# Mixture-of-experts layers interleaved with top-k gated self-attention and cross-attention

A Trainium2 kernel in raw Bass, and a series of changes to it. Each change is traced through the code, then its result is given.

The residual stream `x` stays in SBUF while six stages run over it: `m0a`, `a0`, `m0b`, `m1a`, `a1` and `m1b`. Each compute engine runs its own stream through `run_all`; the `Moe` stages go over four chunks of 16 units, `Sparse` over eight batches of eight steps, and `Cross` over four chunks of 16 heads. Matmul results pass through eight PSUM banks, which ACT and DVE read, and Pool does part of the elementwise work that needs no PSUM. Semaphores made by `events` order the engines: every instruction that ends a task increments one, and `wait(e, ev, n)` holds an engine until n such increments have come. During a stage's last chunk or batch, `ahead` calls the next stage's `first`, so that its opening work is mixed into the units of the stage that is ending.

## The inputs

The reference program's inputs, by name, type and shape:

~~~text
L0_attn_x: float32 [8, 256, 128]
L0_attn_Wq: float32 [128, 128]
L0_attn_bq: float32 [128]
L0_attn_Wk: float32 [128, 128]
L0_attn_bk: float32 [128]
L0_attn_Wv: float32 [128, 128]
L0_attn_bv: float32 [128]
L0_attn_Wo: float32 [128, 128]
L0_attn_bo: float32 [128]
L0_attn_Wd: float32 [64, 64]
L0_attn_bd: float32 [64]
L0_attn_Wg: float32 [64, 128]
L0_attn_bg: float32 [64]
L0_attn_Wgp: float32 [128, 64]
L0_attn_bgp: float32 [128]
L0_ffn_gate_w: float32 [128, 8]
L0_ffn_dense_1_w: float32 [8, 512, 128]
L0_ffn_dense_1_b: float32 [8, 512]
L0_ffn_dense_2_w: float32 [8, 128, 256]
L0_ffn_dense_2_b: float32 [8, 128]
L1_attn_source_embedding: float32 [256, 128]
L1_attn_value_embedding: float32 [256, 128]
L1_attn_Wq: float32 [128, 1024]
L1_attn_bq: float32 [1024]
L1_attn_Wk: float32 [128, 1024]
L1_attn_bk: float32 [1024]
L1_attn_Wv: float32 [128, 1024]
L1_attn_bv: float32 [1024]
L1_attn_Wo: float32 [1024, 128]
L1_attn_bo: float32 [128]
L1_attn_ln_g: float32 [128]
L1_attn_ln_b: float32 [128]
L1_ffn_W1: float32 [8, 256, 128]
L1_ffn_b1: float32 [8, 256]
L1_ffn_W2: float32 [8, 128, 256]
L1_ffn_b2: float32 [8, 128]
L1_ffn_Wg: float32 [8, 128]
L1_ffn_bg: float32 [8]
~~~

## The kernel

This version passes the check below. Parts that the changes do not touch are left out, as marked.

~~~python
from contextlib import ExitStack
import numpy as np
import concourse.bass as bass
from concourse import mybir
P = 128
F32 = mybir.dt.float32
BF16 = mybir.dt.bfloat16
U32 = mybir.dt.uint32
ALU = mybir.AluOpType
ACT = mybir.ActivationFunctionType
B, S, D = 8, 256, 128
T = B * S
NT = T // P
CT = 4
CN = CT * P
NC = NT // CT
E = 8
PARTS = 3
AHEAD = 2
ALPHA, LIMIT = 1.702, 9.0
LN_EPS, LN_EPS2 = 1e-5, 1e-12
H0, DH0 = 8, 16
TOPK = max(int(S * 0.1), 1)
ROUNDS = -(-TOPK // 8)
H1, DH1 = 16, 64
FB = H1 // 2
def fields(*sizes):
    at, out = 0, {}
    for name, n in sizes:
        out[name] = (at, at + n)
        at += n
    return out, at
# ... lines 33 to 41 left out
PKB, NB = fields(("identb", P), ("sel", E * P), ("blkT", FB // 2 * P))
class Chain:
    def __init__(self, eng, sem, base, met):
        self.eng, self.sem, self.base, self.n, self.met = eng, sem, base, 0, met
    def __call__(self, ins):
        self.n += 1
        ins.then_inc(self.sem, 1)
        alone(self.eng, self.sem, self.base + self.n, self.met)
def wait(eng, ev, n):
    if not isinstance(n, int) or n > 0:
        eng.wait_ge(ev, n + 1)
# ... lines 53 to 59 left out
def build(nc, packed, packed_b, x_in, out):
    ctx = ExitStack()
    with ctx:
        def sb(name, cols, dt=F32, rows=P):
            return ctx.enter_context(nc.sbuf_tensor(name, [rows, cols], dt))
        def sem(name):
            return ctx.enter_context(nc.semaphore(name))
        counted = []
        def events(stage, names):
            made = {n: sem(f"{stage}_{n}") for n in names}
            counted.extend(made.values())
            return made
        bank = [ctx.enter_context(nc.psum_tensor(f"bank{i}", [P, CN], F32)) for i in range(8)]
# ... lines 73 to 77 left out
        where.update({k: (pkb, a, b) for k, (a, b) in PKB.items()})
        def cst(name, a=0, b=None, rows=slice(0, P)):
            t, lo, hi = where[name]
            return t[rows, lo + a:hi if b is None else lo + b]
# ... lines 82 to 107 left out
        class Moe:
            def __init__(self, kind, x_ready, sems, before, taken_over=lambda which, e: None):
                self.x_ready = x_ready
                self.taken_over = taken_over
# ... lines 112 to 116 left out
            PREP_LINKS = 12
            BANK = [4, 5, 6] * 5 + [5]
            APART = [4, 2, 4] + [3] * 12 + [2]
            def dve_norm(self, e, c):
                g = self.base + c
                if isinstance(c, int) and c == 0:
# ... lines 123 to 131 left out
            def pool_rstd(self, e, c):
# ... lines 133 to 136 left out
                e.tensor_tensor(rstd[:, 0:CT], rstd[:, CT:2 * CT], mhalf[:, 0:CT], ALU.pow).then_inc(self.ev["rstd"], 1)
            def dve_xn(self, e, c):
                g = self.base + c
                wait(e, self.ev["rstd"], g + 1)
# ... lines 141 to 144 left out
                i.then_inc(self.ev["xn"], 1)
            def pe_T(self, e, c):
                g = self.base + c
                wait(e, self.ev["xn"], g + 1)
# ... lines 149 to 153 left out
            def act_xnT(self, e, c):
                g = self.base + c
                wait(e, self.ev["T"], g + 1)
                e.activation(xnT[:, bass.ds(c * CN, CN)], bank[0][:, :], ACT.Copy).then_inc(self.ev["xnT"], 1)
            def pe_LT(self, e, c):
                g = self.base + c
                wait(e, self.ev["xnT"], g + 1)
                e.matmul(bank[0][0:E, :], cst(self.k + "_gw"), xnT[:, bass.ds(c * CN, CN)],
                         start=True, stop=True).then_inc(self.ev["LT"], 1)
            def act_lgT(self, e, c):
                g = self.base + c
                wait(e, self.ev["LT"], g + 1)
                bias = cst(self.k + "_gb", rows=slice(0, E))
                e.activation(lgT[:, :], bank[0][0:E, :], ACT.Identity, bias=bias).then_inc(self.ev["lgT"], 1)
            def pe_LG(self, e, c):
                g = self.base + c
# ... lines 170 to 188 left out
            def act_th(self, e, c):
                g = self.base + c
                wait(e, self.ev["dif"], g + 1)
                e.activation(small["th"][:, :], small["dif"][:, :], ACT.Tanh, scale=0.5).then_inc(self.ev["th"], 1)
# ... lines 193 to 202 left out
                def bc(a):
                    return a.unsqueeze(2).to_broadcast([P, 2 * CT, E])
                def wide(a):
                    return a.rearrange("p (k e) -> p k e", e=E)
# ... lines 207 to 228 left out
            def act_cT(self, e, c):
                g = self.base + c
                wait(e, self.ev["CT"], g + 1)
                e.activation(combT[:, bass.ds(c * CN, CN)], bank[0][:, :].bitcast(BF16)[0:PARTS * E, 0:CN],
                             ACT.Copy).then_inc(self.ev["cT"], 1)
            HOOKS = dict(
# ... lines 235 to 238 left out
            def hooks(self, which, e, u, c, nxt):
                if nxt is None:
                    self.ahead(which, e, u)
                elif u in self.HOOKS[which]:
                    self.HOOKS[which][u](self, e, nxt)
            def first(self, which, e, pos):
                if pos in self.HOOKS[which]:
                    self.HOOKS[which][pos](self, e, 0)
            def before(self, c, u, k):
                return (self.base + c) * 2 * E + (u - k if u < AHEAD else max(u - k, 0))
            def pe_first(self, e, c, u):
                g = self.base + c
                if u == 0:
                    wait(e, self.ev["xnT"], g + 1)
                wait(e, self.ev["s2"] if self.glu else self.ev["sg"], self.before(c, u, (2 if self.glu else self.APART[u]) - 1))
                xc = xnT[:, bass.ds(c * CN, CN)]
                if self.glu:
                    if u % 4 == 0:
                        e.wait_ge(s_w[u // 4], 16)
                    for s in range(2):
                        w = (u % 4 * 2 + s) * P
                        i = e.matmul(bank[4 + 2 * s + u % 2][:, :], cst(f"m0_w1{u // 4}", w, w + P), xc, start=True, stop=True)
                else:
                    i = e.matmul(bank[self.BANK[u]][:, :], cst("m1_w1", u * P, u * P + P), xc, start=True, stop=True)
                i.then_inc(self.ev["h"], 1)
            def pe_comb(self, e, c, x_):
                if x_ == 0:
                    alone(e, self.ev["cT"], self.base + c + 1, s_const)
                alone(e, self.ev["s2"], self.before(c, 2 * x_, 2), s_const)
                e.matmul(bank[2 + x_ % 2][:, :], cst("sel", x_ * P, x_ * P + P, slice(0, PARTS * E)),
                         combT[:, bass.ds(c * CN, CN)], start=True, stop=True).then_inc(self.ev["cb"], 1)
            def pe_second(self, e, c, u):
                g = self.base + c
                if u == 0:
                    alone(e, self.ev["ye"], g, s_const)
                    for k in range(PARTS):
                        e.matmul(bank[1][:, :], b2p[self.k][:, k * D:k * D + D], combT[:, bass.ds(c * CN, CN)],
                                 start=k == 0, stop=False)
                wait(e, self.hbuf, g * 2 * E + u + 1)
                w2 = cst(f"m0_w2{u // 4}", u % 4 * D, u % 4 * D + D) if self.glu else cst("m1_w2", u * D, u * D + D)
                e.matmul(bank[1][:, :], w2, hb[:, (u % 4) * CN:(u % 4 + 1) * CN],
                         start=False, stop=u == 2 * E - 1).then_inc(self.ev["y"], 1)
            def act_unit(self, e, c, u):
                wait(e, self.ev["h"], (self.base + c) * 2 * E + u + 1)
                wait(e, self.ev["s2"], self.before(c, u, 1))
                o = sg[:, (u % 2) * CN:(u % 2 + 1) * CN]
                if self.glu:
                    i = e.activation(o, bank[4 + u % 2][:, :], ACT.Silu, bias=b1s[:, u:u + 1], scale=ALPHA)
                else:
                    i = e.activation(o, bank[self.BANK[u]][:, :], ACT.Relu, bias=cst("m1_b1", u, u + 1))
                i.then_inc(self.ev["sg"], 1)
            def dve_h(self, e, c, u, ahead=True):
                wait(e, self.ev["s2"], (self.base + c) * 2 * E + u + 1)
                wait(e, self.ev["y"], self.before(c, u, 3) if ahead else (self.base + c) * 2 * E)
                e.scalar_tensor_tensor(out=hb[:, (u % 4) * CN:(u % 4 + 1) * CN], in0=vb[:, (u % 2) * CN:(u % 2 + 1) * CN],
                                       scalar=1.0 - LIMIT, in1=s2b[:, (u % 2) * CN:(u % 2 + 1) * CN],
                                       op0=ALU.max, op1=ALU.mult).then_inc(self.hbuf, 1)
            def dve_unit(self, e, c, u, last):
                U, q = (self.base + c) * 2 * E, slice((u % 2) * CN, (u % 2 + 1) * CN)
                cb = bank[2 + u // 2 % 2][:, :]
                if self.glu:
                    wait(e, self.hbuf, self.before(c, u, 1))
                    wait(e, self.ev["h"], U + u + 1)
                    e.tensor_scalar(vb[:, q], bank[6 + u % 2][:, :], b1v[:, u:u + 1], LIMIT + 1.0, ALU.add, ALU.min)
                wait(e, self.ev["sg"], U + u + 1)
                if u % 2 == 0:
                    wait(e, self.ev["cb"], (self.base + c) * E + u // 2 + 1)
                if self.glu:
                    e.scalar_tensor_tensor(out=s2b[:, q], in0=sg[:, q], scalar=SILU_MAX, in1=cb,
                                           op0=ALU.min, op1=ALU.mult).then_inc(self.ev["s2"], 1)
                    if last is not None:
                        self.dve_h(e, *last)
                else:
                    wait(e, self.ev["y"], self.before(c, u, 3))
                    e.tensor_tensor(hb[:, (u % 4) * CN:(u % 4 + 1) * CN], sg[:, q], cb, ALU.mult).then_inc(self.ev["s2"], 1)
            def rotated(self, c, nxt):
                own = [(c, u) for u in range(AHEAD, 2 * E)]
                return own + ([(nxt, u) for u in range(AHEAD)] if nxt is not None else [None] * AHEAD)
            def start(self, which, e):
                for u in range(AHEAD):
                    if which == "pe":
                        self.pe_first(e, 0, u)
                        if u % 2 == 0:
                            self.pe_comb(e, 0, u // 2)
                    elif which == "act":
                        self.act_unit(e, 0, u)
                    elif which == "dve":
                        self.dve_unit(e, 0, u, (0, u - 1, False) if u else None)
# ... lines 327 to 354 left out
            def dve_chunk(self, e, c, nxt):
# ... lines 356 to 367 left out
                e.scalar_tensor_tensor(out=x[:, bass.ds(c * CN, CN)], in0=bank[0][:, :],
                                       scalar=0.5 / ALPHA if self.glu else 0.5, in1=x[:, bass.ds(c * CN, CN)],
                                       op0=ALU.mult, op1=ALU.add).then_inc(self.ev["x"], 1)
            def pool_chunk(self, e, c, nxt):
                for u in range(2 * E):
                    self.hooks("pool", e, u, c, nxt)
                    if nxt is None:
                        self.ahead("pool", e, u + 0.5)
            def run(self, which, e, start, ahead, bank0_free):
                self.ahead, self.bank0_free = ahead, bank0_free
                start(which, e)
                self.start(which, e)
                chunk = dict(pe=self.pe_chunk, act=self.act_chunk, dve=self.dve_chunk, pool=self.pool_chunk)[which]
                with e.Fori(0, NC - 1) as c:
                    chunk(e, c, c + 1)
                chunk(e, NC - 1, None)
        class Sparse:
            PAIRS = H0 // 2
            STEPS = 2 * PAIRS
            TK = 2 * (2 * ROUNDS - 1)
            SCALE = DH0 ** -0.5
            def __init__(self, name, x_ready):
                self.x_ready = x_ready
                self.ev = events(name, ("st", "mv", "ve", "rstd", "xn", "T", "xT", "q", "qe", "k", "ke", "V", "Ve", "th", "gs", "gp",
                          "gate", "S", "c", "tk", "nm", "e", "mk", "p", "PT", "pT", "PV", "den", "nrm", "aT", "aTe",
                          "ds", "mi", "mx", "o", "x"))
            def dve_norm(self, e, b, p):
                self.x_ready(e, b, p)
                for t in range(2):
# ... lines 397 to 402 left out
            def pool_rstd(self, e, b, p):
                alone(e, self.ev["mv"], b + 1, s_const)
                e.tensor_scalar(rstd[:, CT:CT + 2], mv[:, 1:4:2], LN_EPS, None, ALU.add).then_inc(self.ev["ve"], 1)
                wait(e, self.ev["ve"], b + 1)
                e.tensor_tensor(rstd[:, 0:2], rstd[:, CT:CT + 2], mhalf[:, 0:2], ALU.pow).then_inc(self.ev["rstd"], 1)
            def dve_xn(self, e, b, p):
                wait(e, self.ev["rstd"], b + 1)
                wait(e, self.ev["T"], b)
# ... lines 411 to 413 left out
                i.then_inc(self.ev["xn"], 1)
            def pe_T(self, e, b, p):
                wait(e, self.ev["xn"], b + 1)
                wait(e, self.ev["gate"], b)
# ... lines 418 to 420 left out
            def act_xT(self, e, b, p):
                wait(e, self.ev["T"], b + 1)
                e.activation(axT[:, :], bank[0][:, 0:S], ACT.Copy, accum_out=xsum[:, :]).then_inc(self.ev["xT"], 1)
            def pe_q(self, e, b, p):
                wait(e, self.ev["xT"], b + 1)
                for n in range(2):
                    i = e.matmul(bank[0][:, n * S:n * S + S], cst("a0_wq", n * P, n * P + P), axT[:, :], start=True, stop=True)
                i.then_inc(self.ev["q"], 1)
# ... lines 429 to 434 left out
            def pe_k(self, e, b, p):
                wait(e, self.ev["qe"], b + 1)
                for n in range(2):
                    i = e.matmul(bank[0][:, n * S:n * S + S], cst("a0_wk", n * P, n * P + P), axT[:, :], start=True, stop=True)
                i.then_inc(self.ev["k"], 1)
# ... lines 440 to 445 left out
            def pe_V(self, e, b, p):
                alone(e, self.ev["ke"], b + 1, s_const)
                for t in range(2):
                    e.matmul(bank[0][:, t * P:t * P + P], axT[:, t * P:t * P + P], cst("a0_wv"), start=True, stop=True)
                e.matmul(bank[0][0:64, S:S + 1], cst("a0_wg"), xsum[:, :], start=True, stop=True).then_inc(self.ev["V"], 1)
            def act_th(self, e, b, p):
                wait(e, self.ev["V"], b + 1)
                e.activation(gsm[:, 0:1], bank[0][0:64, S:S + 1], ACT.Tanh, bias=bgh[:, :], scale=0.5 / S).then_inc(self.ev["th"], 1)
# ... lines 454 to 461 left out
            def pe_gp(self, e, b, p):
                alone(e, self.ev["Ve"], b + 1, s_const)
                e.matmul(bank[0][:, 0:1], cst("a0_wgp", rows=slice(0, 64)), gsm[:, 1:2], start=True, stop=True).then_inc(self.ev["gp"], 1)
            def dve_gate(self, e, b, p):
                wait(e, self.ev["gp"], b + 1)
                g = gate[p]
                e.tensor_scalar(g[:, 0:1], bank[0][:, 0:1], cst("a0_bgp"), None, ALU.add).then_inc(self.ev["gs"], 1)
                wait(e, self.ev["gs"], b + 1)
                e.tensor_scalar(g[:, 1:2], g[:, 0:1], -1.0, 1.0, ALU.mult, ALU.add).then_inc(self.ev["gate"], 1)
            def pe_S(self, e, A, a):
                p, m = a // self.STEPS % 2, a % self.PAIRS
                if a % self.STEPS == 0:
                    wait(e, self.ev["ke"], self.batch(A, a) + 1)
                if not (isinstance(A, int) and A < 2):
                    wait(e, self.ev["c"], A - 1)
                qt = a // self.PAIRS % 2
                for n in range(2):
                    r = slice(32 * m, 32 * m + DH0)
                    i = e.matmul(bank[4 + a % 2][:, n * S:n * S + S], qT[p][r, n * S + qt * P:n * S + qt * P + P],
                                 kT[p][r, n * S:n * S + S], start=True, stop=True)
                i.then_inc(self.ev["S"], 1)
# ... lines 483 to 510 left out
            def pool_sel(self, e, A, a):
                m = m8s[:, (a % 2) * 16 * ROUNDS:(a % 2 + 1) * 16 * ROUNDS].rearrange("p (n k) -> p n k", n=2)
                alone(e, self.ev["tk"], A * self.TK + 2, s_const)
                if not (isinstance(A, int) and A < 2):
                    alone(e, self.ev["e"], A - 1, s_const)
                e.tensor_scalar(negm[:, (a % 2) * 2:(a % 2) * 2 + 2], m[:, :, 0], -self.SCALE, None, ALU.mult).then_inc(self.ev["nm"], 1)
                alone(e, self.ev["tk"], A * self.TK + self.TK, s_const)
                alone(e, self.ev["p"], A, s_const)
# ... lines 519 to 526 left out
                q = slice((a % 2) * 2 * S, (a % 2 + 1) * 2 * S)
                e.tensor_tensor(pS[:, q], msk[:, :], eS[:, q], ALU.mult).then_inc(self.ev["p"], 1)
            def act_e(self, e, A, a):
                wait(e, self.ev["nm"], A + 1)
# ... lines 531 to 550 left out
            def pe_PV(self, e, A, a):
                p, g, m = a // self.STEPS % 2, a // self.PAIRS % 2, a % self.PAIRS
                W = DH0 + 1
# ... lines 554 to 565 left out
            def dve_nrm(self, e, b, g):
                W = DH0 + 1
                o = bank[2 + g][:, 0:H0 * W].rearrange("p (h d) -> p h d", h=H0)
                wait(e, self.ev["PV"], b * self.STEPS + (g + 1) * self.PAIRS)
                if not (isinstance(b, int) and b == 0):
                    wait(e, self.ev["aT"], b)
                e.reciprocal(rden[:, :], o[:, :, DH0]).then_inc(self.ev["den"], 1)
                wait(e, self.ev["den"], 2 * b + g + 1)
                e.tensor_tensor(attn[:, g * P:g * P + P].rearrange("p (h d) -> p h d", h=H0), o[:, :, 0:DH0],
                                rden[:, :].unsqueeze(2).to_broadcast([P, H0, DH0]), ALU.mult).then_inc(self.ev["nrm"], 1)
            def pe_aT(self, e, b, p):
                wait(e, self.ev["nrm"], 2 * b + 2)
                wait(e, self.ev["x"], b)
# ... lines 579 to 581 left out
            def act_aT(self, e, b, p):
                wait(e, self.ev["aT"], b + 1)
                e.activation(aT[:, :], bank[1][:, 0:S], ACT.Copy).then_inc(self.ev["aTe"], 1)
            def pe_ds(self, e, b, p):
                wait(e, self.ev["aTe"], b + 1)
                e.matmul(bank[1][:, 0:S], cst("a0_wd"), aT[:, :], start=True, stop=True).then_inc(self.ev["ds"], 1)
            def dve_mix(self, e, b, p):
                wait(e, self.ev["ds"], b + 1)
                wait(e, self.ev["o"], b)
                e.tensor_scalar(mixt[:, :], bank[1][:, 0:S], cst("a0_bd"), gate[p][:, 0:1], ALU.add, ALU.mult).then_inc(self.ev["mi"], 1)
                wait(e, self.ev["mi"], b + 1)
                e.scalar_tensor_tensor(out=mix[:, :], in0=aT[:, :], scalar=gate[p][:, 1:2], in1=mixt[:, :],
                                       op0=ALU.mult, op1=ALU.add).then_inc(self.ev["mx"], 1)
            def pe_o(self, e, b, p):
                wait(e, self.ev["mx"], b + 1)
                for t in range(2):
                    e.matmul(bank[1][:, t * P:t * P + P], mix[:, t * P:t * P + P], cst("a0_wo"), start=True, stop=False)
                    i = e.matmul(bank[1][:, t * P:t * P + P], cst("ones", rows=slice(0, 1)), cst("a0_bo", rows=slice(0, 1)),
                                 start=False, stop=True)
                i.then_inc(self.ev["o"], 1)
            def dve_x(self, e, b, p):
                wait(e, self.ev["o"], b + 1)
                xb = x[:, bass.ds(b * S, S)]
                e.tensor_tensor(xb, bank[1][:, 0:S], xb, ALU.add).then_inc(self.ev["x"], 1)
            def batch(self, A, a):
                return A // self.STEPS if isinstance(A, int) else self.b_of(A, a)
            TASKS = dict(
                dve=((0, dve_norm, 1), (1, dve_xn, 1), (6, dve_Ve, 1), (6, dve_mix, -1), (7, dve_x, -1)),
                pool=((0, pool_rstd, 1),),
                pe=((1, pe_T, 1), (2, pe_q, 1), (3, pe_k, 1), (4, pe_V, 1), (6, pe_gp, 1),
                    (3, pe_aT, -1), (4, pe_ds, -1)),
                act=((1, act_xT, 1), (2, act_qe, 1), (3, act_ke, 1), (4, act_th, 1), (3, act_aT, -1)))
            def tasks(self, which, e, b, a, first, final):
                r, p = a % self.STEPS, a // self.STEPS % 2
                for at, task, to in self.TASKS[which]:
                    if at == r and not (to > 0 and final) and not (to < 0 and first):
                        task(self, e, b + to, (p + 1) % 2)
            def step(self, which, e, b, a, first=False, final=False):
                r = a % self.STEPS
                A = b * self.STEPS + r
                self.b_of = lambda A_, a_: b + (a_ // self.STEPS - a // self.STEPS)
                def at(n):
                    if first and r + n < 0 or final and r + n >= self.STEPS:
                        return None
                    return A + n, a + n
                def call(f, n):
                    if at(n) is not None:
                        f(e, *at(n))
                if which == "pe":
                    call(self.pe_S, 2)
                    if r == 6 and not first:
                        self.pe_o(e, b - 1, 0)
                    call(self.pe_PT, -1)
                    call(self.pe_PV, -2)
                elif which == "act":
                    call(self.act_e, 0)
                    call(self.act_c, 2)
                    call(self.act_pT, -1)
                elif which == "pool":
                    self.tasks(which, e, b, a, first, final)
                    call(self.pool_sel, 0)
                else:
                    if r == 0 and not first:
                        self.dve_gate(e, b, a // self.STEPS % 2)
                    if r == 3 and not first:
                        self.dve_nrm(e, b - 1, 1)
                    if r == 7:
                        self.dve_nrm(e, b, 0)
                    self.tasks(which, e, b, a, first, final)
                    call(self.dve_topk, 0)
                if which in ("pe", "act"):
                    self.tasks(which, e, b, a, first, final)
                if final:
                    self.ahead(which, e, 2 * r)
                    self.ahead(which, e, 2 * r + 1)
            def first(self, which, e, pos):
                if pos == 2:
                    e.wait_ge(s_const, 3)
                for r, task, to in self.TASKS[which]:
                    if to > 0 and pos == 2 * r + 1:
                        task(self, e, 0, 0)
                if which == "dve" and pos == 15:
                    self.dve_gate(e, 0, 0)
            def run(self, which, e, start, ahead, bank0_free):
                start(which, e)
                self.ahead = ahead
                for A in range(2):
                    if which == "pe":
                        self.pe_S(e, A, A)
                    if which == "act":
                        self.act_c(e, A, A)
                N_ = self.STEPS
                for r in range(N_):
                    self.step(which, e, 0, r, first=True)
                with e.Fori(0, (B - 2) // 2) as i:
                    for a in range(N_, 3 * N_):
                        self.step(which, e, 2 * i + a // N_, a)
                for r in range(N_):
                    self.step(which, e, B - 1, N_ + r, final=True)
                if which == "pe":
                    A = B * N_
                    self.pe_PT(e, A - 1, 2 * N_ - 1)
                    for n in (2, 1):
                        self.pe_PV(e, A - n, 2 * N_ - n)
                    self.pe_aT(e, B - 1, 1), self.pe_ds(e, B - 1, 1), self.pe_o(e, B - 1, 1)
                elif which == "act":
                    self.act_pT(e, B * N_ - 1, 2 * N_ - 1)
                    self.act_aT(e, B - 1, 1)
                elif which == "dve":
                    self.dve_nrm(e, B - 1, 1), self.dve_mix(e, B - 1, 1), self.dve_x(e, B - 1, 1)
        class Unit:
            def __init__(self, c, g):
# ... lines 694 to 696 left out
                else:
                    self.n, self.w, self.N = 2 * c + 2 + g, "q", CN
                    self.src, self.to = xnT[:, bass.ds(c * CN, CN)], qn
        def each_block(task, first, apart=1):
            return [(first + apart * f, task, f) for f in range(FB // 2)]
        class Cross:
            G = FB // 2
            base = 0
            def __init__(self, name, x_ready):
                self.x_ready = x_ready
                self.ev = events(name, ("st", "mv", "ve", "rstd", "xn", "T", "xT", "q", "rr", "mn", "ex", "eq", "sq", "ss", "sse", "ri", "sp", "rT",
                          "rp", "rb", "qn", "S", "e", "PV", "de", "den", "nrm", "O", "z", "z2", "st2", "mv2", "ve2",
                          "rstd2", "x", "V", "Ve", "keep"))
            def dve_norm(self, e, c):
                self.x_ready(e, c)
                for t in range(CT):
# ... lines 713 to 718 left out
            def pool_rstd(self, e, c):
# ... lines 720 to 722 left out
                e.tensor_tensor(rstd[:, 0:CT], rstd[:, CT:2 * CT], mhalf[:, 0:CT], ALU.pow).then_inc(self.ev["rstd"], 1)
            def dve_xn(self, e, c):
                wait(e, self.ev["rstd"], c + 1)
                wait(e, self.ev["T"], c)
# ... lines 727 to 730 left out
                i.then_inc(self.ev["xn"], 1)
            def pe_T(self, e, c):
                wait(e, self.ev["xn"], c + 1)
                wait(e, self.ev["mn"], self.G * 2 * (c + 1))
# ... lines 735 to 737 left out
            def act_xT(self, e, c):
                wait(e, self.ev["T"], c + 1)
                e.activation(xnT[:, bass.ds(c * CN, CN)], bank[0][:, :], ACT.Copy).then_inc(self.ev["xT"], 1)
            def to(self, u, f):
                f += self.G * u.g
                return u.to[:, f * u.N:f * u.N + u.N]
            def pe_q(self, e, u, f):
                if u.w == "q" and u.g == 0 and f == 0:
                    wait(e, self.ev["xT"], u.c + 1)
                wait(e, self.ev["mn"], self.G * u.n + f)
                if f == 0:
                    wait(e, self.ev["qn"], self.G * u.n)
                f += self.G * u.g
                e.matmul(bank[0][:, 0:u.N], cst("a1_w" + u.w, f * P, f * P + P), u.src, start=True, stop=True).then_inc(self.ev["q"], 1)
            def act_relu(self, e, u, f):
                F = f + self.G * u.g
                wait(e, self.ev["q"], self.G * u.n + f + 1)
                wait(e, self.ev["eq"], self.G * u.n + max(f - 1, 0))
                e.activation(rrb[:, (f % 2) * CN:(f % 2) * CN + u.N], bank[0][:, 0:u.N], ACT.Relu,
                             bias=cst("a1_b" + u.w, F, F + 1)).then_inc(self.ev["rr"], 1)
            def dve_min(self, e, u, f):
                F = f + self.G * u.g
                wait(e, self.ev["rr"], self.G * u.n + f + 1)
                wait(e, self.ev["eq"], self.G * u.n + max(f - 1, 0))
                e.tensor_scalar(exb[:, (f % 2) * CN:(f % 2) * CN + u.N], bank[0][:, 0:u.N], cst("a1_b" + u.w, F, F + 1),
                                0.0, ALU.add, ALU.min).then_inc(self.ev["mn"], 1)
            def act_ex(self, e, u, f):
                wait(e, self.ev["mn"], self.G * u.n + f + 1)
                b = slice((f % 2) * CN, (f % 2) * CN + u.N)
                e.activation(exb[:, b], exb[:, b], ACT.Exp).then_inc(self.ev["ex"], 1)
            def dve_elu(self, e, u, f):
                b = slice((f % 2) * CN, (f % 2) * CN + u.N)
                if u.w == "q" and f == 0:
                    v = 2 * H1 * u.c - H1 + H1 * u.g
                    wait(e, self.ev["S"], max(v, 0) if isinstance(v, int) else v)
                wait(e, self.ev["ex"], self.G * u.n + f + 1)
                e.scalar_tensor_tensor(out=self.to(u, f), in0=exb[:, b], scalar=-1.0, in1=rrb[:, b],
                                       op0=ALU.add, op1=ALU.add).then_inc(self.ev["eq"], 1)
            def act_sq(self, e, u, f):
                wait(e, self.ev["eq"], self.G * u.n + f + 1)
                wait(e, self.ev["ss"], self.G * u.n + max(f - 1, 0))
                e.activation(sqb[:, (f % 2) * CN:(f % 2) * CN + u.N], self.to(u, f), ACT.Square).then_inc(self.ev["sq"], 1)
            def pe_ss(self, e, u, f):
                wait(e, self.ev["sq"], self.G * u.n + f + 1)
# ... lines 782 to 785 left out
            def act_sse(self, e, u):
                wait(e, self.ev["ss"], self.G * u.n + self.G)
                wait(e, self.ev["ri"], u.n)
                e.activation(ssb[:, 0:u.N // P * FB], bank[7][:, 0:u.N // P * FB], ACT.Copy).then_inc(self.ev["sse"], 1)
# ... lines 790 to 806 left out
                wait(e, self.ev["sp"], u.n * 5 + 5)
                to = bank[7][:, :].bitcast(BF16)
                for t in range(u.N // P):
                    i = e.transpose(to[0:PARTS * FB, t * P:t * P + P], rp3[:, t * PARTS * FB:(t + 1) * PARTS * FB], cst("identb"))
                i.then_inc(self.ev["rT"], 1)
            def act_rT(self, e, u):
                wait(e, self.ev["rT"], u.n + 1)
                wait(e, self.ev["rb"], self.G * u.n)
                e.activation(rp[:, 0:u.N], bank[7][:, :].bitcast(BF16)[0:PARTS * FB, 0:u.N], ACT.Copy).then_inc(self.ev["rp"], 1)
            def pe_rb(self, e, u, f):
                wait(e, self.ev["rp"], u.n + 1)
                wait(e, self.ev["qn"], self.G * u.n + max(f - 1, 0))
                if f == 0 and u.g == 1 and u.w == "q" and not isinstance(u.c, int):
                    wait(e, self.ev["xT"], u.c + 2)
                e.matmul(bank[7 * (f % 2)][:, 0:u.N], cst("blkT", f * P, f * P + P, slice(0, PARTS * FB)), rp[:, 0:u.N],
                         start=True, stop=True).then_inc(self.ev["rb"], 1)
            def dve_qn(self, e, u, f):
                wait(e, self.ev["rb"], self.G * u.n + f + 1)
                e.tensor_tensor(self.to(u, f), bank[7 * (f % 2)][:, 0:u.N], self.to(u, f), ALU.mult).then_inc(self.ev["qn"], 1)
            def pe_V(self, e, n):
                t, half = n // 2, n % 2
                wait(e, self.ev["Ve"], max(n - 1, 0))
                e.matmul(bank[7 * half][:, :], cst("a1_val", t * P, t * P + P), cst("a1_wv", half * CN, half * CN + CN),
                         start=True, stop=True).then_inc(self.ev["V"], 1)
            def dve_V(self, e, n):
                t, half = n // 2, n % 2
                wait(e, self.ev["V"], n + 1)
                v = VO[:, :].rearrange("p (t f s d) -> p t f s d", t=2, f=FB, s=3)[:, t, 4 * half:4 * half + 4, 0:3:2, :]
                e.tensor_tensor(v, bank[7 * half][:, :].rearrange("p (f s d) -> p f s d", s=2, d=DH1),
                                cst("a1_bv", half * CN, half * CN + CN).rearrange("p (f s d) -> p f s d", s=2, d=DH1),
                                ALU.add).then_inc(self.ev["Ve"], 1)
            def pe_S(self, e, c, h):
                r, f = slice(64 * (h % 2), 64 * (h % 2) + 64), h // 2
                if h % 2 == 0:
                    wait(e, self.ev["qn"], FB * (c + 1) + f + 1)
                for t in range(2):
                    wait(e, self.ev["e"], 2 * (c * H1 + h) + t - 1 if h else 2 * c * H1)
                    e.matmul(bank[2 + t][:, :], kn[r, f * S + t * P:f * S + t * P + P], qn[r, f * CN:f * CN + CN],
                             start=True, stop=True).then_inc(self.ev["S"], 1)
            def act_e(self, e, c, h):
                for t in range(2):
                    wait(e, self.ev["S"], 2 * (c * H1 + h) + t + 1)
                    wait(e, self.ev["PV"], c * H1 + h - 1)
                    e.activation(AT[:, ((h % 2) * 2 + t) * CN:((h % 2) * 2 + t + 1) * CN], bank[2 + t][:, :], ACT.Exp,
                                 scale=DH1 ** -0.5).then_inc(self.ev["e"], 1)
            def pe_PV(self, e, c, h):
                wait(e, self.ev["de"], c * H1 + h - 1)
# ... lines 854 to 869 left out
            def dve_rec(self, e, c, f):
                q = slice((f % 2) * CN, (f % 2 + 1) * CN)
                wait(e, self.ev["de"], c * H1 + 2 * f + 2)
                e.reciprocal(denb[:, q], denb[:, q]).then_inc(self.ev["den"], 1)
            def dve_nrm(self, e, c, f):
                q = slice((f % 2) * CN, (f % 2 + 1) * CN)
                wait(e, self.ev["den"], FB * c + f + 1)
                e.tensor_tensor(ctxb[:, q], ctxb[:, q], denb[:, q], ALU.mult).then_inc(self.ev["nrm"], 1)
            def pe_O(self, e, c, f):
                if f == 0:
# ... lines 880 to 901 left out
                def row(name):
                    return cst(name).unsqueeze(1).to_broadcast([P, CT, D])
# ... lines 904 to 914 left out
            def pool_keep(self, e, c):
                alone(e, self.ev["xn"], c + 1, s_const)
                alone(e, self.ev["z"], c, s_const)
                e.tensor_copy(tkeep[:, :], xn[:, :]).then_inc(self.ev["keep"], 1)
# ... lines 919 to 923 left out
            UNIT = dict(
# ... lines 925 to 928 left out
            NORM = dict(pe=[(5, pe_T)], act=[(5, act_xT)], dve=[(3, dve_norm), (4, dve_xn)], pool=[(3, pool_rstd)])
            def unit(self, which, e, u, k, of=slice(None)):
                for at, task, *f in [t for t in self.UNIT[which] if t[0] == k][of]:
                    task(self, e, u, *f)
            def norm(self, which, e, c, k):
                for at, task in self.NORM[which]:
                    if at == k:
                        task(self, e, c)
            def step(self, which, e, c, h, nxt, last=None):
                half, k = h // 8, h % 8
                u = Unit(nxt if half else c, 1 - half) if half == 0 or nxt is not None else None
                def beside(of=slice(None)):
                    if u is not None:
                        self.unit(which, e, u, k, of)
# ... lines 943 to 991 left out
            def chunk(self, which, e, c, nxt):
# ... lines 993 to 1008 left out
                if which == "pool":
                    self.pool_tail(e, c)
                    self.pool_end(e, c)
            def first(self, which, e, pos):
                if pos == 1 and which == "pe":
                    wait(e, ms["x"], m1a.base + NC - 1)
                for n in range(2 * pos - 2, 2 * pos) if pos in (1, 2) else ():
                    if which == "pe":
# ... lines 1017 to 1019 left out
                if pos == 0 and which == "dve":
                    wait(e, ms["T"], m1a.base + NC)
                if pos == 3 and which in ("pe", "act"):
                    wait(e, self.ev["Ve"], 4)
# ... lines 1024 to 1030 left out
            def run(self, which, e, start, ahead, bank0_free):
                start(which, e)
                self.ahead = ahead
                if which == "pe":
                    self.pe_S(e, 0, 0)
                for h in range(3):
                    self.step(which, e, 0, h, None)
                with e.Fori(0, NC - 1) as c:
                    self.chunk(which, e, c, c + 1)
                self.chunk(which, e, NC - 1, None)
# ... lines 1041 to 1048 left out
        VO = sb("VO", 2 * FB * 3 * DH1)
        AT = hb
# ... lines 1051 to 1071 left out
        SILU_MAX = float(ALPHA * LIMIT / (1.0 + np.exp(-ALPHA * LIMIT)))
# ... lines 1073 to 1103 left out
        def after(stage):
            return lambda e, c: wait(e, stage.ev["x"], stage.base + c + 1)
        ms = events("moe", ("st", "mv", "ve", "rstd", "xn", "T", "xnT", "LT", "lgT", "LG", "dif", "th", "c3",
                                           "CT", "cT", "h", "cb", "sg", "s2", "hb", "y", "ye", "yt", "x", "dv"))
        def a0_done(which, e):
            wait(e, a0.ev["gate"] if which == "pe" else a0.ev["T"], B)
        def a1_done(which, e):
            if which == "pe":
                wait(e, a1.ev["qn"], FB // 2 * (2 + 2 * NC))
            else:
                wait(e, a1.ev["keep"], NC)
                wait(e, a1.ev["T"], NC)
        def a0_x_ready(e, b, p):
            if isinstance(b, int) and b == 0:
                wait(e, m0a.ev["x"], m0a.base + 1)
                wait(e, ms["T"], m0a.base + NC)
            else:
                wait(e, m0a.ev["x"], m0a.base + NC)
        m0a = Moe("swiglu", lambda e, c: e.wait_ge(s_x0[int(not isinstance(c, int) or c > 0)], 16), ms, 0)
        a0 = Sparse("a0", a0_x_ready)
        m0b = Moe("swiglu", lambda e, c: wait(e, a0.ev["x"], 2 if isinstance(c, int) and c == 0 else B), ms, 1, a0_done)
        m1a = Moe("relu", after(m0b), ms, 2)
        a1 = Cross("a1", after(m1a))
        m1b = Moe("relu", after(a1), ms, 3, a1_done)
        stages = [m0a, a0, m0b, m1a, a1, m1b]
        last = stages[-1]
        def run_all(which, e):
            for n, stage in enumerate(stages):
                def start(which, e, n=n):
                    if n == 0:
                        for pos in range(16):
                            stages[0].first(which, e, pos)
                    elif stages[n - 1] is a0:
                        wait(e, a0.ev["x"], B)
                    elif stages[n - 1] is a1:
                        wait(e, a1.ev["z"], NC)
                    elif stage is m1a:
                        wait(e, ms["s2"], stage.base * 2 * E)
                    elif which != "pool":
                        wait(e, stages[n - 1].ev["x"], stages[n - 1].base + NC)
                def ahead(which, e, pos, n=n):
                    if n == 0 and which == "dve" and pos == 0:
                        setup_late(e)
                    if n + 1 < len(stages):
                        stages[n + 1].first(which, e, pos)
                def bank0_free(e, n=n):
                    if n + 1 < len(stages) and stages[n + 1] is a0:
                        wait(e, a0.ev["gate"], 1)
                    elif n + 1 < len(stages) and stages[n + 1] is a1:
                        wait(e, a1.ev["qn"], 3 * FB // 2)
                stage.run(which, e, start, ahead, bank0_free)
        block = ctx.enter_context(nc.Block())
        xv = x_in.rearrange("b (t p) d -> p (b t) d", p=P)
        @block.sync
        def _(e):
            e.dma_start(pk[0][:, :], packed[0]).then_inc(s_ld[0], 16)
            def load_x(n, a, b):
                e.dma_start(x[:, a * D:b * D].rearrange("p (t d) -> p t d", d=D), xv[:, a:b, :]).then_inc(s_x0[n], 16)
# ... lines 1162 to 1169 left out
            e.wait_ge(s_start, 1)
            wait(e, last.ev["x"], B if last is a0 else last.base + NC)
            e.dma_start(out.rearrange("b (t p) d -> p (b t) d", p=P), x[:, :].rearrange("p (t d) -> p t d", d=D)).then_inc(s_out, 16)
            e.wait_ge(s_out, 16)
# ... lines 1174 to 1181 left out
        def _(e):
            e.wait_ge(s_start, 1)
            e.wait_ge(s_const, 2)
            run_all("act", e)
        @block.vector
        def _(e):
            e.wait_ge(s_start, 1)
            setup_dve(e)
            run_all("dve", e)
# ... lines 1191 to 1203 left out
def kernel(**inputs):
# ... lines 1205 to 1209 left out
    def rows(v):
        return np.broadcast_to(v.reshape(1, -1), (P, v.size))
    def cols(v, n=P):
        return v.reshape(-1, n).T
    def heads(w):
        o = np.zeros((w.shape[1], 8, 32), np.float32)
        o[:, :, :DH0] = w.T.reshape(w.shape[1], 8, DH0)
        return o
# ... lines 1218 to 1259 left out
    def arg(name, a):
        arrays[name] = np.ascontiguousarray(a)
        return nc.dram_tensor(name, a.shape, mybir.dt.from_np(a.dtype), kind="ExternalInput").ap()
# ... lines 1263 to 1266 left out
    out = nc.dram_tensor("out", (B, S, D), F32, kind="ExternalOutput").ap()
# ... lines 1268 to 1271 left out
~~~

## The check

Each version is built for the chip and then run in the instruction-level simulator with its race detector on. The run must end, and the outputs must be finite and agree with the reference within bounds. A version can fail by a data race (a PSUM bank conflict among them), a semaphore race, a deadlock, NaN or inf, wrong values, a read of memory that it has not written, or a refusal by the build. The simulator fills memory that was never written with NaN and refuses most reads of bytes that still belong to an earlier tile.

## Change 1, to the kernel above

~~~diff
--- before.py
+++ after.py
@@ -15,6 +15,7 @@
 CN = CT * P
 NC = NT // CT
 E = 8
+NSTAGES = 6
 PARTS = 3
 AHEAD = 2
 ALPHA, LIMIT = 1.702, 9.0
@@ -606,10 +607,10 @@
             def batch(self, A, a):
                 return A // self.STEPS if isinstance(A, int) else self.b_of(A, a)
             TASKS = dict(
-                dve=((0, dve_norm, 1), (1, dve_xn, 1), (6, dve_Ve, 1), (6, dve_mix, -1), (7, dve_x, -1)),
+                dve=((0, dve_norm, 1), (1, dve_xn, 1), (6, dve_Ve, 1), (6, dve_mix, -1), (7, dve_gate, 1), (7, dve_x, -1)),
                 pool=((0, pool_rstd, 1),),
                 pe=((1, pe_T, 1), (2, pe_q, 1), (3, pe_k, 1), (4, pe_V, 1), (6, pe_gp, 1),
-                    (3, pe_aT, -1), (4, pe_ds, -1)),
+                    (3, pe_aT, -1), (4, pe_ds, -1), (6, pe_o, -1)),
                 act=((1, act_xT, 1), (2, act_qe, 1), (3, act_ke, 1), (4, act_th, 1), (3, act_aT, -1)))
             def tasks(self, which, e, b, a, first, final):
                 r, p = a % self.STEPS, a // self.STEPS % 2
@@ -629,8 +630,6 @@
                         f(e, *at(n))
                 if which == "pe":
                     call(self.pe_S, 2)
-                    if r == 6 and not first:
-                        self.pe_o(e, b - 1, 0)
                     call(self.pe_PT, -1)
                     call(self.pe_PV, -2)
                 elif which == "act":
@@ -641,8 +640,6 @@
                     self.tasks(which, e, b, a, first, final)
                     call(self.pool_sel, 0)
                 else:
-                    if r == 0 and not first:
-                        self.dve_gate(e, b, a // self.STEPS % 2)
                     if r == 3 and not first:
                         self.dve_nrm(e, b - 1, 1)
                     if r == 7:
@@ -658,10 +655,8 @@
                 if pos == 2:
                     e.wait_ge(s_const, 3)
                 for r, task, to in self.TASKS[which]:
-                    if to > 0 and pos == 2 * r + 1:
+                    if to > 0 and pos == 2 * r + 2:
                         task(self, e, 0, 0)
-                if which == "dve" and pos == 15:
-                    self.dve_gate(e, 0, 0)
             def run(self, which, e, start, ahead, bank0_free):
                 start(which, e)
                 self.ahead = ahead
@@ -1125,7 +1120,7 @@
         m1a = Moe("relu", after(m0b), ms, 2)
         a1 = Cross("a1", after(m1a))
         m1b = Moe("relu", after(a1), ms, 3, a1_done)
-        stages = [m0a, a0, m0b, m1a, a1, m1b]
+        stages = [m0a, a0, m0b, m1a, a1, m1b][:NSTAGES]
         last = stages[-1]
         def run_all(which, e):
             for n, stage in enumerate(stages):
~~~

The change moves `pe_o` and `dve_gate` into the `TASKS` table, shifts batch 0's tasks in `first` from `2 * r + 1` to `2 * r + 2`, and adds `NSTAGES`. Two things are to be checked: whether `dve_gate` overwrites `gate[p]` only after `dve_mix` has read it for the earlier batch, and whether every task with `to > 0` has a position at which `first` is called.

`tasks` calls `task(self, e, b + to, (p + 1) % 2)`, so within a step group `dve_mix` for batch b-1 and `dve_gate` for batch b+1 use one `gate[p]`. `dve_mix` is issued at r = 6 and `dve_gate` at r = 7 on the DVE's in-order queue. Between them `dve_nrm` waits for `den` from its own `reciprocal`, so the reads have ended. This place holds.

`Moe.hooks` calls `self.ahead(which, e, u)` with a unit number, and `2 * E` is 16, so whole positions run from 0 to 15. `dve_gate` has r = 7, and 2 * 7 + 2 is 16. The direct call at 15 is deleted, so batch 0's `gate` increment is never issued.

`run_all` gives `m0a` a `bank0_free` that waits for `a0.ev["gate"]` at 1. The DVE closes `m0a`'s last chunk by reading `bank[0]`, which the PE must fill, and that instruction brings `m0a.ev["x"]` to 4, which the DVE's `start` of `a0` requires. The first `gate` increment left is batch 1's, beyond that point. The PE waits for `gate`, the DVE for the PE, and neither moves.

Verdict: it deadlocks.

Result: the version deadlocked.

~~~text
DeadlockException: Deadlock detected!
simulate(): machine quiescent with 19 timeline(s) still parked — deadlock:
  Core 0: DVE waits for PE, PE waits for DVE.
  The program has branches, so an instruction said to be still to come may never run.
  Core 0: DVE is stuck at I-3492 (TensorScala
~~~

## Change 2, to the kernel above

~~~diff
--- before.py
+++ after.py
@@ -15,6 +15,7 @@
 CN = CT * P
 NC = NT // CT
 E = 8
+NSTAGES = 6
 PARTS = 3
 AHEAD = 2
 ALPHA, LIMIT = 1.702, 9.0
@@ -606,10 +607,10 @@
             def batch(self, A, a):
                 return A // self.STEPS if isinstance(A, int) else self.b_of(A, a)
             TASKS = dict(
-                dve=((0, dve_norm, 1), (1, dve_xn, 1), (6, dve_Ve, 1), (6, dve_mix, -1), (7, dve_x, -1)),
+                dve=((0, dve_norm, 1), (1, dve_xn, 1), (6, dve_Ve, 1), (6, dve_mix, -1), (7, dve_gate, 1), (7, dve_x, -1)),
                 pool=((0, pool_rstd, 1),),
                 pe=((1, pe_T, 1), (2, pe_q, 1), (3, pe_k, 1), (4, pe_V, 1), (6, pe_gp, 1),
-                    (3, pe_aT, -1), (4, pe_ds, -1)),
+                    (3, pe_aT, -1), (4, pe_ds, -1), (6, pe_o, -1)),
                 act=((1, act_xT, 1), (2, act_qe, 1), (3, act_ke, 1), (4, act_th, 1), (3, act_aT, -1)))
             def tasks(self, which, e, b, a, first, final):
                 r, p = a % self.STEPS, a // self.STEPS % 2
@@ -629,8 +630,6 @@
                         f(e, *at(n))
                 if which == "pe":
                     call(self.pe_S, 2)
-                    if r == 6 and not first:
-                        self.pe_o(e, b - 1, 0)
                     call(self.pe_PT, -1)
                     call(self.pe_PV, -2)
                 elif which == "act":
@@ -641,8 +640,6 @@
                     self.tasks(which, e, b, a, first, final)
                     call(self.pool_sel, 0)
                 else:
-                    if r == 0 and not first:
-                        self.dve_gate(e, b, a // self.STEPS % 2)
                     if r == 3 and not first:
                         self.dve_nrm(e, b - 1, 1)
                     if r == 7:
@@ -660,8 +657,6 @@
                 for r, task, to in self.TASKS[which]:
                     if to > 0 and pos == 2 * r + 1:
                         task(self, e, 0, 0)
-                if which == "dve" and pos == 15:
-                    self.dve_gate(e, 0, 0)
             def run(self, which, e, start, ahead, bank0_free):
                 start(which, e)
                 self.ahead = ahead
@@ -1125,7 +1120,7 @@
         m1a = Moe("relu", after(m0b), ms, 2)
         a1 = Cross("a1", after(m1a))
         m1b = Moe("relu", after(a1), ms, 3, a1_done)
-        stages = [m0a, a0, m0b, m1a, a1, m1b]
+        stages = [m0a, a0, m0b, m1a, a1, m1b][:NSTAGES]
         last = stages[-1]
         def run_all(which, e):
             for n, stage in enumerate(stages):
~~~

The change lists `pe_o` and `dve_gate` in `TASKS` instead of calling them directly in `step` and `first`, and adds an `NSTAGES` slice. Two things are to be checked: whether the waits of `pe_gp`, `pe_o`, `dve_Ve` and `dve_mix` can all be met in the new issue order, and whether `dve_gate` at step 7 writes `gate[p]` only after `dve_mix` has read its previous contents.

At step 6 the DVE issues `dve_Ve` for batch b+1, then `dve_mix` for b-1; the PE now issues `pe_gp`, then `pe_o`. `pe_V` and `act_th`, which come before `dve_Ve` in the chain, stand at step 4. `pe_gp` waits for `Ve`, whose task the DVE issues before `dve_mix`. `dve_mix` waits for `ds`, from `pe_ds` at step 4, and for `o` of earlier batches only. `pe_o` waits for `mx`, which `dve_mix` makes. At step 7 `dve_gate` needs `gp` and `dve_x` needs `o`, both from PE step 6. Every wait points to an earlier task, so no circle forms.

Batches b-1 and b+1 share `gate[p]`. `dve_mix` reads it at step 6; at r == 7 `dve_nrm` comes before `self.tasks` and waits for its own `den`. The Trainium skill's PSUM page calls VectorE's queue strict FIFO, so both reads of `gate[p]` have ended before `dve_gate` writes.

The counts agree too: position 15 of `first` gives one gate and the seven non-final batches give seven, which makes the B = 8 that `a0_done` requires.

Verdict: it passes the check.

Result: the version passed the check.

## Change 3, to the kernel above

~~~diff
--- before.py
+++ after.py
@@ -822,17 +822,17 @@
                          start=True, stop=True).then_inc(self.ev["rb"], 1)
             def dve_qn(self, e, u, f):
                 wait(e, self.ev["rb"], self.G * u.n + f + 1)
-                e.tensor_tensor(self.to(u, f), bank[7 * (f % 2)][:, 0:u.N], self.to(u, f), ALU.mult).then_inc(self.ev["qn"], 1)
+                e.tensor_tensor(self.to(u, f), bank[6 + f % 2][:, 0:u.N], self.to(u, f), ALU.mult).then_inc(self.ev["qn"], 1)
             def pe_V(self, e, n):
                 t, half = n // 2, n % 2
                 wait(e, self.ev["Ve"], max(n - 1, 0))
-                e.matmul(bank[7 * half][:, :], cst("a1_val", t * P, t * P + P), cst("a1_wv", half * CN, half * CN + CN),
+                e.matmul(bank[6 + half][:, :], cst("a1_val", t * P, t * P + P), cst("a1_wv", half * CN, half * CN + CN),
                          start=True, stop=True).then_inc(self.ev["V"], 1)
             def dve_V(self, e, n):
                 t, half = n // 2, n % 2
                 wait(e, self.ev["V"], n + 1)
                 v = VO[:, :].rearrange("p (t f s d) -> p t f s d", t=2, f=FB, s=3)[:, t, 4 * half:4 * half + 4, 0:3:2, :]
-                e.tensor_tensor(v, bank[7 * half][:, :].rearrange("p (f s d) -> p f s d", s=2, d=DH1),
+                e.tensor_tensor(v, bank[6 + half][:, :].rearrange("p (f s d) -> p f s d", s=2, d=DH1),
                                 cst("a1_bv", half * CN, half * CN + CN).rearrange("p (f s d) -> p f s d", s=2, d=DH1),
                                 ALU.add).then_inc(self.ev["Ve"], 1)
             def pe_S(self, e, c, h):
~~~

The change makes `dve_qn` read `bank[6 + f % 2]` and moves `pe_V` and `dve_V` to `bank[6 + half]`, in place of banks 0 and 7. Two things are to be checked: whether `bank[6]` is free of `m1a`'s units when `pe_V` writes it, and whether `dve_qn` reads, for each `f`, the bank that `pe_rb` wrote.

`Cross.first` issues `pe_V` for n = 0 and 1 at position 1 of `m1a`'s last chunk. With `half = 0`, `pe_V` now writes `bank[6]`. Its own wait is on `Ve` at `max(n - 1, 0)`, which is 0 and so no wait; before it stands only `ms["x"]` at `m1a.base + NC - 1`, the x of the chunk before.

`BANK[2]` is 6. `rotated` starts the last chunk at unit `AHEAD` = 2, so at position 0 the PE writes unit 2's product into `bank[6]`, and `act_unit` reads it there. That read is signalled by `sg` at 176 + 3 = 179. No wait in `pe_V`, nor the x of the earlier chunk, covers it. The PE's write for n = 0 and ACT's read of unit 2 touch all partitions of one bank unordered, which the Trainium skill's PSUM page describes as a collision that the hardware does not arbitrate.

`dve_qn` holds a second fault: `pe_rb` still writes `bank[7 * (f % 2)]`, so for even f the product lies in bank 0 while bank 6 is read. That comes later, since PE and ACT wait for `Ve` at 4 at position 3. The race on bank 6 is met first.

Verdict: it fails with a data race.

Result: the version failed with a data race.

~~~text
PsumBankConflict: PSUM bank conflict (core 0): Activation READ(bank6) and the earlier PE WRITE(bank6) both use PSUM bank 6, partitions 0-31, and nothing orders them: the earlier instruction is PE instruction #1589 and engine Activation is only synchronized with PE instructions through #1581. Two engines may not access one 2048-byte PSUM bank within the same 32-partition quadrant at the same time, reads included and whether or not their bytes overlap (here partitions 0-127 on PE and 0-127 on Activation): the bank is one single-ported RAM per partition and the hardware does not arbitrate. On trn2 the NEFF runs to completion and NRT reports TRAINIUM_NC_ERROR_TYPE_PSUM_COLLISION (NRT_EXEC_COMPLETED_WITH_ERR, code 1004), a colliding read can return corrupted data and a colliding Activation or DVE write is mostly dropped; measured for every pairing of a PE write, an Activation read or write and a DVE read or write in one block, clean across quadrants and across banks. Order the two with a semaphore wait, or put them on different banks. (neuron-cc's scheduler fences such pairs, in a pass concourse does not run; Tile serializes the accesses to each PSUM bank.)
[cut]
~~~

## Change 4, to the kernel above

~~~diff
--- before.py
+++ after.py
@@ -250,7 +250,7 @@
                 g = self.base + c
                 if u == 0:
                     wait(e, self.ev["xnT"], g + 1)
-                wait(e, self.ev["s2"] if self.glu else self.ev["sg"], self.before(c, u, (2 if self.glu else self.APART[u]) - 1))
+                wait(e, self.ev["s2"] if self.glu else self.ev["sg"], self.before(c, u, 1))
                 xc = xnT[:, bass.ds(c * CN, CN)]
                 if self.glu:
                     if u % 4 == 0:
@@ -259,7 +259,7 @@
                         w = (u % 4 * 2 + s) * P
                         i = e.matmul(bank[4 + 2 * s + u % 2][:, :], cst(f"m0_w1{u // 4}", w, w + P), xc, start=True, stop=True)
                 else:
-                    i = e.matmul(bank[self.BANK[u]][:, :], cst("m1_w1", u * P, u * P + P), xc, start=True, stop=True)
+                    i = e.matmul(bank[4 + u % 2][:, :], cst("m1_w1", u * P, u * P + P), xc, start=True, stop=True)
                 i.then_inc(self.ev["h"], 1)
             def pe_comb(self, e, c, x_):
                 if x_ == 0:
@@ -285,7 +285,7 @@
                 if self.glu:
                     i = e.activation(o, bank[4 + u % 2][:, :], ACT.Silu, bias=b1s[:, u:u + 1], scale=ALPHA)
                 else:
-                    i = e.activation(o, bank[self.BANK[u]][:, :], ACT.Relu, bias=cst("m1_b1", u, u + 1))
+                    i = e.activation(o, bank[4 + u % 2][:, :], ACT.Relu, bias=cst("m1_b1", u, u + 1))
                 i.then_inc(self.ev["sg"], 1)
             def dve_h(self, e, c, u, ahead=True):
                 wait(e, self.ev["s2"], (self.base + c) * 2 * E + u + 1)
~~~

The change has the relu `Moe` alternate its first matmul between banks 4 and 5 instead of rotating by `BANK`, and waits a fixed distance on `sg` instead of `APART`. Two things are to be checked: whether `pe_first`'s wait on `sg` covers `act_unit`'s read of the same bank two units earlier, across chunks too, and whether preceding stages have released both banks by then.

`pe_first` waits for `sg` at `self.before(c, u, 1)`. With U = (base + c) * 16 this is U + u - 1, reached when `act_unit` has read unit u-2, the previous user of `bank[4 + u % 2]`. For u = 0 and 1 the `AHEAD` branch gives U - 1 and U, units 14 and 15 of the chunk before; a chunk has 16 units, so parity carries over. `APART[u] - 1` was 1, 2 or 3, so no wait became looser.

The stricter wait closes no circle. `act_unit` for u-2 needs its own `h` and `s2` through unit u-4. That `dve_unit` needs `cb` of its own pair and `y` only through unit u-8, so nothing it needs comes from `pe_first` for u or later.

`m1a` begins behind `ms["s2"]` at `stage.base * 2 * E` = 128, the last `m0b` unit. Its `s2` instruction follows `sg`, so ACT has read banks 4 and 5. `m1b` begins behind `a1.ev["z"]` at 4. Units 0 and 1 open banks 4 and 5, the same banks that `BANK[0]` and `BANK[1]` name, behind the same waits. Every reuse of either bank is ordered.

Verdict: it passes the check.

Result: the version passed the check.

## Change 5, on top of change 2

~~~diff
--- before.py
+++ after.py
@@ -607,9 +607,9 @@
             def batch(self, A, a):
                 return A // self.STEPS if isinstance(A, int) else self.b_of(A, a)
             TASKS = dict(
-                dve=((0, dve_norm, 1), (1, dve_xn, 1), (6, dve_Ve, 1), (6, dve_mix, -1), (7, dve_gate, 1), (7, dve_x, -1)),
+                dve=((0, dve_norm, 1), (1, dve_xn, 1), (5, dve_Ve, 1), (6, dve_mix, -1), (6, dve_gate, 1), (7, dve_x, -1)),
                 pool=((0, pool_rstd, 1),),
-                pe=((1, pe_T, 1), (2, pe_q, 1), (3, pe_k, 1), (4, pe_V, 1), (6, pe_gp, 1),
+                pe=((1, pe_T, 1), (2, pe_q, 1), (3, pe_k, 1), (4, pe_V, 1), (5, pe_gp, 1),
                     (3, pe_aT, -1), (4, pe_ds, -1), (6, pe_o, -1)),
                 act=((1, act_xT, 1), (2, act_qe, 1), (3, act_ke, 1), (4, act_th, 1), (3, act_aT, -1)))
             def tasks(self, which, e, b, a, first, final):
@@ -655,7 +655,7 @@
                 if pos == 2:
                     e.wait_ge(s_const, 3)
                 for r, task, to in self.TASKS[which]:
-                    if to > 0 and pos == 2 * r + 1:
+                    if to > 0 and pos == 2 * r + 2:
                         task(self, e, 0, 0)
             def run(self, which, e, start, ahead, bank0_free):
                 start(which, e)
~~~

The change moves `dve_Ve`, `pe_gp` and `dve_gate` one step earlier in `TASKS` and places batch 0's tasks at `2 * r + 2` in `first`. Two things are to be checked: whether `dve_mix` has read `gate[p]` before `dve_gate` overwrites it in the same step, and whether every batch-0 task falls on a position at which `first` is called.

At step 6 the DVE list gives `dve_mix` for batch b-1, then `dve_gate` for b+1, on one `gate[p]`. `dve_mix` reads column 0, waits for `mi`, then reads column 1 in the instruction that makes `mx`. `dve_gate` first writes column 0, whose read in `dve_mix` was closed by `mi`. It then waits for `gs` before writing column 1. The Trainium skill's TensorE page states that DVE is strict FIFO, so the column 1 read, issued before the `gs` instruction, has ended by then.

The feeding waits also hold: `dve_Ve` and `pe_gp` stand at step 5, one after `pe_V` and `act_th`, and `dve_gate` at step 6 follows `pe_gp`.

In `first`, `2 * r + 2` with r from 0 to 6 gives the even positions 2 to 14. `Moe.hooks` offers 0 to 15 because `2 * E` is 16, so each entry with `to > 0` is called. `pe_V` and `act_th` fall at 10, `dve_Ve` and `pe_gp` at 12, `dve_gate` at 14. Batch 0's `gate` increment therefore exists for `bank0_free` and for batch 1's `pe_T`.

Verdict: it passes the check.

Result: the version passed the check.

## Change 6, on top of change 5

~~~diff
--- before.py
+++ after.py
@@ -655,7 +655,7 @@
                 if pos == 2:
                     e.wait_ge(s_const, 3)
                 for r, task, to in self.TASKS[which]:
-                    if to > 0 and pos == 2 * r + 2:
+                    if to > 0 and pos == 2 * r + 1:
                         task(self, e, 0, 0)
             def run(self, which, e, start, ahead, bank0_free):
                 start(which, e)
~~~

The change returns batch 0's tasks in `first` from position `2 * r + 2` to `2 * r + 1`, one position earlier each. Two things are to be checked: whether the tasks at position 1 need nothing guarded by the `s_const` wait at position 2, and whether the waits of `dve_Ve`, `pe_gp` and `dve_gate` can all be met among the work of `m0a`'s last chunk.

At position 1 only the r = 0 entries run, as in the kernel above: `dve_norm` and `pool_rstd`. `pool_rstd` reads `mv`, the immediate `LN_EPS` and `mhalf`, and `m0a`'s own `pool_rstd` has already used `mhalf` for its chunks. `dve_norm` is held by `a0_x_ready`, which waits for `m0a.ev["x"]` at 1 and `ms["T"]` at 4, both made by earlier work; on the DVE, `setup_late` at position 0 stands in front. The entries from r = 1 on start at position 3, behind `e.wait_ge(s_const, 3)`.

`pe_V` and `act_th` stand at 9, `dve_Ve` and `pe_gp` at 11, `dve_gate` at 13. `rotated` puts unit p + 2 at position p, so before position 11 the PE has issued the first matmuls through unit 12. The DVE's units up to there need `h` and `cb` no later than that, and `y` only from older units. The DVE thus reaches `dve_Ve` while the PE holds at `pe_gp`, as it does in the kernel above, where both stand at position 13.

`dve_gate` at 13 then finds `gp` at 1 from position 11. Its `gate` increment falls inside the 16 positions and satisfies `bank0_free`, so the last chunk completes.

Verdict: it passes the check.

Result: the version passed the check.
